# Retimed ScalarE tap slots, and a reworked hand-over of the carry bank between ScalarE, VectorE and TensorE

A Trainium2 kernel in raw Bass, reviewed for correctness before it was run.

## The reference

~~~python
import numpy as np
import jax
import jax.numpy as jnp
def _softmax(x, axis=-1):
    return jax.nn.softmax(x, axis=axis)
def _gelu(x):
    return jax.nn.gelu(x, approximate=True)
def _silu(x):
    return jax.nn.silu(x)
def _sigmoid(x):
    return jax.nn.sigmoid(x)
def _layernorm(x, axis=-1, eps=1e-05):
    m = jnp.mean(x, axis=axis, keepdims=True)
    v = jnp.var(x, axis=axis, keepdims=True)
    return (x - m) / jnp.sqrt(v + eps)
def _scatter_add(tgt, idx, src, axis=0):
    return tgt.at[idx].add(src)
def _segment_sum(src, seg, n):
    return jax.ops.segment_sum(src, seg, n)
kernel_name = 'mk_cond_resid_d1_seqx_r2_9e0c90'
def setup_inputs(seed: int=0):
    np.random.seed(seed)
    _w = jnp.asarray
    def _rec_inputs():
        import jax
        import jax.numpy as jnp
        _rk = jax.random.key(seed)
        x = -0.0003929 + 0.9999 * jax.random.normal(jax.random.fold_in(_rk, 1), (2, 2048, 512), jnp.float32)
        _lenS = 2048 - jax.random.randint(jax.random.fold_in(_rk, 7), (2,), 0, max(1, 2048 // 4) + 1, jnp.int32)
        _lenS2 = 2048 - jax.random.randint(jax.random.fold_in(_rk, 8), (2,), 0, max(1, 2048 // 4) + 1, jnp.int32)
        cond_2048 = 0.00782532 + 1.00527 * jax.random.normal(jax.random.fold_in(_rk, 11), (2, 1024), jnp.float32)
        return (x, cond_2048)
    x, cond_2048 = _rec_inputs()
    def _L0_cond_setup():
        import jax, jax.numpy as jnp
        import numpy as np
        B, S, D_MODEL, D_INNER, D_STATE = (4, 2048, 512, 1024, 16)
        key = jax.random.key(seed)
        ks = jax.random.split(key, 12)
        inp = {'x': jax.random.normal(ks[0], (B, S, D_MODEL), jnp.float32), 't_emb': jax.random.normal(ks[1], (B, D_INNER), jnp.float32), 'W_in': jax.random.normal(ks[2], (2 * D_INNER, D_MODEL), jnp.float32) * 0.02, 'W_conv': jax.random.normal(ks[3], (D_INNER, 1, 4), jnp.float32) * 0.1, 'b_conv': jnp.zeros((D_INNER,), jnp.float32), 'ln_g': jnp.ones((D_INNER,), jnp.float32), 'ln_b': jnp.zeros((D_INNER,), jnp.float32), 'W_xproj': jax.random.normal(ks[4], (3 * D_STATE, D_INNER), jnp.float32) * 0.02, 'W_dt': jax.random.normal(ks[5], (D_STATE, D_STATE), jnp.float32) * 0.01, 'b_dt': jax.random.uniform(ks[6], (D_STATE,), jnp.float32) * 0.1, 'A_log': jax.random.normal(ks[7], (D_STATE,), jnp.float32) * 0.1, 'D': jnp.ones((D_INNER,), jnp.float32) * 0.1, 'W_out': jax.random.normal(ks[8], (D_MODEL, D_INNER), jnp.float32) * 0.02}
        return inp
    _L0_cond_all = _L0_cond_setup()
    _L0_cond_in = {k: v for k, v in _L0_cond_all.items() if k in ('W_in', 'W_conv', 'b_conv', 'ln_g', 'ln_b', 'W_xproj', 'W_dt', 'b_dt', 'A_log', 'D', 'W_out')}
    del _L0_cond_all
    return {'x': x, 'cond_2048': cond_2048, 'L0_cond_W_in': _L0_cond_in['W_in'], 'L0_cond_W_conv': _L0_cond_in['W_conv'], 'L0_cond_b_conv': _L0_cond_in['b_conv'], 'L0_cond_ln_g': _L0_cond_in['ln_g'], 'L0_cond_ln_b': _L0_cond_in['ln_b'], 'L0_cond_W_xproj': _L0_cond_in['W_xproj'], 'L0_cond_W_dt': _L0_cond_in['W_dt'], 'L0_cond_b_dt': _L0_cond_in['b_dt'], 'L0_cond_A_log': _L0_cond_in['A_log'], 'L0_cond_D': _L0_cond_in['D'], 'L0_cond_W_out': _L0_cond_in['W_out']}
def reference(x, cond_2048, L0_cond_W_in, L0_cond_W_conv, L0_cond_b_conv, L0_cond_ln_g, L0_cond_ln_b, L0_cond_W_xproj, L0_cond_W_dt, L0_cond_b_dt, L0_cond_A_log, L0_cond_D, L0_cond_W_out):
    import jax
    import jax.numpy as jnp
    def _L0_cond_ref(x, t_emb, W_in, W_conv, b_conv, ln_g, ln_b, W_xproj, W_dt, b_dt, A_log, D, W_out):
        import jax, jax.numpy as jnp
        import numpy as np
        B, S, D_MODEL, D_INNER, D_STATE = (4, 2048, 512, 1024, 16)
        d_inner = W_conv.shape[0]
        d_state = A_log.shape[0]
        xr, gate = jnp.split(x @ W_in.T, 2, axis=-1)
        xr = xr + t_emb[:, None, :]
        xc = jax.lax.conv_general_dilated(xr.transpose(0, 2, 1), W_conv, (1,), [(3, 0)], feature_group_count=d_inner, dimension_numbers=('NCH', 'OIH', 'NCH')) + b_conv[None, :, None]
        xc = jax.nn.silu(xc).transpose(0, 2, 1)
        mu = xc.mean(-1, keepdims=True)
        var = xc.var(-1, keepdims=True)
        xn = (xc - mu) / jnp.sqrt(var + 1e-05) * ln_g + ln_b
        Bm, Cm, dt = jnp.split(xn @ W_xproj.T, 3, axis=-1)
        dt = jnp.tanh(dt @ W_dt.T + b_dt) * 0.01
        A = -jnp.tanh(A_log)
        Ad = 1.0 + dt * A
        Bd = Bm * jnp.minimum(jnp.linalg.norm(xn, axis=-1, keepdims=True), 1.0)
        h0 = jnp.zeros((xn.shape[0], d_state, d_inner), xn.dtype)
        def step(h, inputs):
            ad, bd, xt, ct = inputs
            h = jnp.clip(h * ad[:, :, None] + bd[:, :, None] * xt[:, None, :], -10.0, 10.0)
            yt = jnp.einsum('bd,bdh->bh', ct, h)
            return (h, yt)
        _, ys = jax.lax.scan(step, h0, (Ad.transpose(1, 0, 2), Bd.transpose(1, 0, 2), xn.transpose(1, 0, 2), Cm.transpose(1, 0, 2)))
        y = ys.transpose(1, 0, 2) + D * xn
        return y * jax.nn.silu(gate) @ W_out.T
    x = x + _L0_cond_ref(x, cond_2048, L0_cond_W_in, L0_cond_W_conv, L0_cond_b_conv, L0_cond_ln_g, L0_cond_ln_b, L0_cond_W_xproj, L0_cond_W_dt, L0_cond_b_dt, L0_cond_A_log, L0_cond_D, L0_cond_W_out)
    return x
_drawn_inputs = setup_inputs
def setup_inputs(seed=0):
    import zlib
    import numpy as np
    out = dict(_drawn_inputs(seed))
    spreads = {'L0_cond_b_conv': (0.0, 0.1),
     'L0_cond_ln_g': (1.0, 0.2),
     'L0_cond_ln_b': (0.0, 0.1),
     'L0_cond_D': (0.10000000149011612, 0.6)}
    factors = {'L0_cond_W_dt': 8.0, 'L0_cond_b_dt': 8.0, 'L0_cond_A_log': 8.0}
    for name, (base, spread) in spreads.items():
        noise = np.random.default_rng([zlib.crc32(name.encode()), seed]).standard_normal(out[name].shape)
        drawn = base * np.exp(spread * noise) if base else spread * noise
        out[name] = jnp.asarray(drawn.astype(out[name].dtype))
    for name, factor in factors.items():
        out[name] = (out[name] * factor).astype(out[name].dtype)
    return out
~~~

## The kernel before

This version passed the check below.

Parts that the change does not touch are left out, as marked.

~~~python
import numpy as np
import concourse.bass as bass
from concourse import mybir
from contextlib import ExitStack
BATCH, SEQ, DM, DI, NS, TAPS = 2, 2048, 512, 1024, 16, 4
P = 128
DB = DI // P
CB = DM // P
STEPS = BATCH * SEQ // P
SUB = 32
NSUB = P // SUB
NQ = 4
QN = NS // NQ
TILES = DB * NQ
BANK = 512
CLIP = 10.0
WS = 64.0
EPS = 1e-5
RING = 5
AHEAD = 3
LAG = 4
HOLD = 6
TAPRING = 4
def shape_constants():
# ... lines 25 to 28 left out
    sub = np.tile(sub, (NSUB, 1))
# ... lines 30 to 32 left out
    c128 = np.concatenate([np.eye(P, dtype=np.float32), tri, sub, prefix, -prefix, low], axis=1)
    carry = np.zeros((2, NS, NSUB, NS, SUB), np.float16)
    for n in range(NS):
        carry[:, n, 1:, n, :] = 1.0
        carry[:, n, 0, n, 0] = 1.0
    ones = np.ones((1, NSUB * DI), np.float16)
    return {"c128": c128, "carry": carry.reshape(2 * NS, -1), "ones16": ones}
SEMS = """
xT_in xT_high xT_low tap_done conv_part x0_out x0_in bd0_set bd_ready bd_taken bd_copied u0_set u1_set lend_in0 lend_in1 spans_clear w_piece0 w_piece1 w_piece2 w_piece3 w_high w_low
# ... lines 42 to 45 left out
xr_ready xr_taken xt_ready xt_taken z_ready z_taken zT_ready zT_high zT_taken
mb_taken nb_ready nb_taken nbl_taken carry_ready carry_taken lend_set
hend_ready hend_taken yT_taken gate_ready gate_taken
out_ready out_taken
halo_saved conv_taken stats aggr rstd moments z0 zb ad scan_p recip weighted bound32 bound16 bound_all p_kept
norm_in xa xg xn_done xh_done xl_done yT_high squares root nrm nb16 tt_done xd_done y_summed kend_done c_out c_in
y_gated yT_in0 yT_in1 carry16
h1_in0 h1_in1 decay0 h1_high h1_low
""".split()
def build(nc, A, out, scratch, r_dram, c_dram, x0_dram):
    F, H = mybir.dt.float32, mybir.dt.float16
    ALU, ACT = mybir.AluOpType, mybir.ActivationFunctionType
    with ExitStack() as S:
        def sb(name, shape, dt=F):
            return S.enter_context(nc.sbuf_tensor(name, shape, dt))
        sem = {n: S.enter_context(nc.semaphore(n)) for n in SEMS}
        w_in = sb("w_in", [P, 2, CB, 2 * DI], H)
        w_out = sb("w_out", [P, 2, DB, DM], H)
        c128 = sb("c128_sb", [P, 2 * P + SUB + 2 * NSUB + 1])
        at = 0
        parts = []
        for width in (P, P, SUB, NSUB, NSUB, 1):
            parts.append(c128[:, at:at + width])
            at += width
        ident, tri, submask, prefix, neg_prefix, neg_low = parts
        cols = sb("cols_sb", [P, DB, 3 + TAPS + BATCH])
        small = sb("small_sb", [NS, 3 * NS + 2 + P])
        spread = small[:, 3 * NS + 2:]
        row_g = sb("row_g", [P, DI])
        row_b = sb("row_b", [P, DI])
        row_d = sb("row_d", [P, DI])
        gw = sb("gw", [P, DB, 3 * NS])
        sums = sb("sums", [P, 2, 3 * NS])
        conv_b = sb("conv_b", [P, BATCH, DB])
        a01 = sb("a01", [NS, 2])
        halfs = sb("halfs", [P, 2])
        unit = sb("unit", [NS, 1])
        idle = sb("idle", [P, 2])
        xf = sb("xf", [P, CB, P])
        x16 = sb("x16", [P, 2, 2, CB, P], H)
        xr = sb("xr", [P, BATCH, DB, TAPS - 1 + P])
        tap = sb("tap", [P, TAPRING, TAPS, P])
        xcT = sb("xcT", [P, DB, P])
        yT = sb("yT", [P, 2, DB, P], H)
        xc = sb("xc", [P, DI])
        ws = sb("ws", [P, 5, DB])
        xn = sb("xn", [P, 2, DI])
        wx, bw = (xn[:, i, 0:3 * NS * DB].rearrange("p (c m) -> p c m", c=DB) for i in range(2))
        xh = sb("xh", [P, DI], H)
        xl = sb("xl", [P, DI], H)
        st = sb("st", [P, 2, 6])
        mom = sb("mom", [P, 2])
        tiny = sb("tiny", [P, 8])
        z = sb("z", [P, 3 * NS])
        zT = sb("zT", [NS, 2, P])
        ad = sb("ad", [NS, 2, P])
        bd = sb("bd", [NS, 2])
        bd128 = sb("bd128", [P, 2])
        pf = sb("pf", [NS, 2, P])
        p_end = sb("p_end", [NS, 2])
        bc = sb("bc", [NS, 2, 2 * P + NS])
        bnd16 = sb("bnd16", [NS, 2, 2, P], H)
        mT = sb("mT", [P, 2, P])
        nbh = sb("nbh", [P, NS], H)
        nbl = sb("nbl", [P, NS], H)
        bqm = sb("bqm", [P, 2, NSUB, 2, NS], H)
        tth = sb("tth", [P, NS, SUB], H)
        ttl = sb("ttl", [P, NS, SUB], H)
        h1 = sb("h1", [P, P])
        x0 = sb("x0", [P, P])
        lend = sb("lend", [NS, DI])
        lend128 = sb("lend128", [P, 2, P])
        spans = sb("spans", [P, 2, NS * P], H)
        pick = sb("pick", [P, P], H)
        zeros = spans[0:NS, 0, 0:2 * P].bitcast(F)
        h16 = sb("h16", [P, 2, P], H)
        ch = xh
        cc = xl
        xs = sb("xs", [P, 2, NSUB, DI], H)
        ts = sb("ts", [P, 2, NSUB, NS * SUB], H)
        low = sb("low", [P, RING, BANK])
        ks = sb("ks", [P, 2, NS, P])
        kend = sb("kend", [P, 2, NS, DB])
        crep = sb("crep", [P, 2, NS, P])
        prod = sb("prod", [P, HOLD, QN, P])
        gate = sb("gate", [P, DI])
        ones = gate[:, 0:P]
        res = sb("res", [P, DM])
        y1 = sb("y1", [P, BANK])
        y16 = [half.bitcast(H).rearrange("t (a d) -> t a d", a=2) for half in (gate[:, 0:BANK], y1[:])]
        xd = [xc[:, 0:BANK], y1[:]]
        ps_fill = S.enter_context(nc.psum_tensor("ps_fill", [P, RING, BANK], F))
        ps_y = S.enter_context(nc.psum_tensor("ps_y", [P, BANK], F))
        ps_job = S.enter_context(nc.psum_tensor("ps_job", [P, 2, BANK], F))
        def since(eng, name, value):
            if isinstance(value, int) and value <= 0:
                return
            eng.wait_ge(sem[name], value)
        JOBS = [(3, 2, "z", 0, 1, 1, 1), (3, 4, "gate", 0, 0, 2, 0), (6, 1, "hend", 0, -1, 1, 1),
                (7, 1, "yT", 1, -1, 2, 1), (8, 4, "gate", 1, 0, 2, 0),
                (15, 1, "zT", 0, 1, 1, 1), (19, 4, "xr", 0, 2, 2, 0),
                (25, 4, "xr", 1, 2, 2, 0), (19, 1, "bd", 0, 1, 1, 1), (26, 1, "nb", 0, 1, 1, 1),
                (33, 11, "conv", 0, 2, 2, 0), (31, 1, "carry", 0, 1, 2, 1), (36, 1, "carry", 1, 1, 2, 1),
                (39, 1, "yT", 0, 0, 2, 1), (43, 12, "out", 0, -1, 1, 1), (46, 9, "conv", 1, 2, 2, 0),
                (57, 1, "xt", 0, 2, 2, 0), (60, 1, "xt", 1, 2, 2, 0)]
        LAST = {(name, i): first + parts - 1 for first, parts, name, i, *_ in JOBS}
        TAKE = {("z", 0): 5, ("gate", 0): 7, ("hend", 0): 6, ("yT", 1): 8, ("gate", 1): 12,
                ("zT", 0): 15, ("bd", 0): 20, ("xr", 0): 22, ("nb", 0): 26,
                ("xr", 1): 29, ("carry", 0): 31, ("carry", 1): 36, ("conv", 0): 44, ("out", 0): 55,
                ("conv", 1): 55, ("yT", 0): 40, ("xt", 0): 58, ("xt", 1): 62}
        TAP_AT = [24, 28, 30, 34, 38, 40, 43, 46]
        Z_AT = 12
        GATED_AT = (39, 7)
        BANK_OF = {(name, i): b for _, _, name, i, _, _, b in JOBS}
        def exists(k, off):
            return not isinstance(k, int) or 0 <= k + off < STEPS
        def bank_free(pe, k, m):
            kk, mm = k, m
            while True:
                mm -= 1
                if mm < 0:
                    mm += len(JOBS)
                    kk = kk - 1
                    if isinstance(kk, int) and kk < -2:
                        return
                _, _, name, i, off, per, b = JOBS[mm]
                if b == JOBS[m][6] and exists(kk, off):
                    pe.wait_ge(sem[name + "_taken"], (kk + off) * per + i + 1)
                    return
        def steps(body):
            for k in range(-2, STEPS + 1):
                body(k, k % 2)
        staged = [ks[:, h].rearrange("p n t -> p (n t)") for h in range(2)]
        staged += [crep[:, h].rearrange("p n t -> p (n t)") for h in range(2)]
        STAGED = len(staged)
        w_in_dram = A["w_inT"].rearrange("(c p) d -> p c d", p=P)
        w_out_dram = A["w_outT"].rearrange("(h c p) d -> p h c d", p=P, h=2)
        pieces = [(w_in_dram[:, c], w_in[:, 0, c], w_in[:, 1, c]) for c in range(CB)]
        for g in range(2):
            part = slice(g * DB // 2, (g + 1) * DB // 2)
            pieces.append((w_out_dram[:, g], w_out[:, 0, part], w_out[:, 1, part]))
        def staged_like(n, piece):
            flat = staged[n % STAGED]
            return flat if len(piece.shape) == 2 else flat.rearrange("p (c d) -> p c d", d=piece.shape[2])
        N_CONST = 16 * 5
        N_FIXED = 16 * 5
        N_ONES = 16 * 2
        N_XSTACK = 16 * 3 * NSUB
        N_STACK = 16 * (3 * NSUB + NSUB - 1)
        N_BOUND = 16 * 3
        N_H1 = 16 * 2
        N_YT = 16 * 2
        def first_chunk(j):
            return isinstance(j, int) and j < BATCH
        def pair(k, p, off):
            q = (p + off) % 2
            return (k + off - q) // 2 + 1
        block = S.enter_context(nc.Block())
        @block.sync
        def _(sp):
            for dst, src in ((c128[:], A["c128"]), (cols[:], A["cols"]),
                             (wx, A["wxT"].rearrange("(c p) m -> p c m", p=P)), (small[:], A["small"]),
                             (lend[:], A["wx_dt"])):
                sp.dma_start(dst, src).then_inc(sem["const_in"], 16)
            def load_piece(n):
                src = pieces[n][0]
                sp.dma_start(staged_like(n, src), src).then_inc(sem[f"w_piece{n % STAGED}"], 16)
            for n in range(STAGED):
                load_piece(n)
            xT_dram = A["xT"].rearrange("b (c p) t -> b p c t", p=P)
            x_dram = A["x"]
            def later_loads():
                loads = []
                for i, row in enumerate((row_g, row_b, row_d)):
                    loads.append((row[:], A["rows"][i:i + 1].broadcast_to([P, DI])))
                for p in range(2):
                    carry = A["carry"].rearrange("r (j c) -> r j c", j=NSUB)
                    loads.append((ts[96:128, p], carry))
                for dst, src in loads:
                    sp.dma_start(dst, src).then_inc(sem["fixed_in"], 16)
                for n in range(STAGED, len(pieces)):
                    sp.wait_ge(sem["w_high"], n - STAGED + 1)
                    sp.wait_ge(sem["w_low"], n - STAGED + 1)
                    load_piece(n)
            def turn(j, i):
                sp.wait_ge(sem["yT_taken"], 2 * j + i + 1)
                since(sp, "out_ready", j)
                for a in range(2):
                    sp.dma_start(yT[:, a, 4 * i:4 * i + 4, :], y16[i][:, a], transpose=True
                                 ).then_inc(sem[f"yT_in{i}"], 16)
            def body(k, p):
                def chunk(off):
                    b = (p + off) % 2
                    c = (k + off - b) // 2 if isinstance(k, int) else (k + (off - b)) // 2
                    return b, c
                if exists(k, 2):
                    b, c = chunk(2)
                    since(sp, "xT_high", k + 2)
                    since(sp, "xT_low", k + 2)
                    sp.dma_start(xf[:], xT_dram[b, :, :, bass.ds(c * P, P)]).then_inc(sem["xT_in"], 16)
                if isinstance(k, int) and k == -2:
                    later_loads()
                if exists(k, -1):
                    b, c = chunk(-1)
                    if not (isinstance(k, int) and k < 2):
                        sp.wait_ge(sem[f"out_done{p}"], 16 * ((k - p) // 2))
                    sp.dma_start(res[:], x_dram[b, bass.ds(c * P, P), :]).then_inc(sem["res_in"], 16)
                if exists(k, 1):
                    j, pn = k + 1, (p + 1) % 2
                    xstack, stack = sem[f"xstack_in{pn}"], sem[f"stack_in{pn}"]
                    since(sp, "filled", TILES * k)
                    sp.wait_ge(sem["xn_done"], j + 1)
                    sp.wait_ge(sem["xh_done"], j + 1)
                    since(sp, "x0_in", 16 * j)
                    sp.dma_start(x0_dram, xn[0:1, pn]).then_inc(sem["x0_out"], 16)
                    for jj in range(NSUB):
                        a = SUB * jj
                        sp.dma_start(xs[0:SUB, pn, jj], xh[a:a + SUB]).then_inc(xstack, 16)
                        sp.dma_start(xs[SUB:2 * SUB, pn, jj], xh[a:a + SUB]).then_inc(xstack, 16)
                    sp.wait_ge(sem["x0_out"], 16 * (j + 1))
                    since(sp, "bd_taken", j)
                    sp.dma_start(x0[:], x0_dram.broadcast_to([NS, DI])).then_inc(sem["x0_in"], 16)
                if exists(k, -1):
                    turn(k - 1, 1)
                if exists(k, 1):
                    sp.wait_ge(sem["xl_done"], j + 1)
                    for jj in range(NSUB):
                        a = SUB * jj
                        sp.dma_start(xs[2 * SUB:3 * SUB, pn, jj], xl[a:a + SUB]).then_inc(xstack, 16)
                if exists(k, 1):
                    sp.wait_ge(sem["weighted"], j + 1)
                    if isinstance(k, int) and k == -1:
                        sp.wait_ge(sem["w_low"], CB)
                        sp.wait_ge(sem["w_high"], CB)
# ... lines 280 to 304 left out
                    for jj in range(NSUB):
                        a = SUB * jj
                        for r, half in ((0, tth), (SUB, ttl), (2 * SUB, tth)):
                            lead = 0 if r == 2 * SUB else 1
                            sp.dma_start(ts[r + lead:r + SUB, pn, jj],
                                         half[a + lead:a + SUB].rearrange("s n t -> s (n t)")).then_inc(stack, 16)
                    sp.wait_ge(sem["lend_set"], 2 * j + 2)
                    if exists(k, -1):
                        sp.wait_ge(sem["hend_taken"], k)
# ... lines 314 to 335 left out
        def _(pe):
# ... lines 337 to 352 left out
            PASSES = ((0, 0), (0, 1), (1, 0))
            def job(k, p, m, part):
                _, parts, name, i, off, per, bank = JOBS[m]
                if not exists(k, off) or name == "yT":
                    return
                j = k + off
                q = (p + off) % 2
                ps = ps_job[:, bank]
                half = slice(i * BANK, (i + 1) * BANK)
# ... lines 362 to 395 left out
                elif name == "nb":
                    last = mm(ps[:, 0:P + NS], bc[:, q, 0:P], bc[:, q, P:2 * P + NS], start=True, stop=True)
                elif name == "carry":
                    for a, b in PASSES:
                        last = mm(ps, bqm[:, a].rearrange("s j d n -> s (j d n)"), (xh, xl)[b][:, half],
# ... lines 401 to 414 left out
            def inputs(j, q, name, i):
# ... lines 416 to 424 left out
                elif name == "nb":
                    pe.wait_ge(sem["weighted"], j + 1)
                elif name == "carry":
                    pe.wait_ge(sem["nb_taken"], j + 1)
                    pe.wait_ge(sem["nbl_taken"], j + 1)
# ... lines 430 to 506 left out
        def _(act):
# ... lines 508 to 523 left out
            def side(k, p, point):
                def take(name, i, off, per):
                    act.wait_ge(sem[name + "_ready"], (k + off) * per + i + 1)
                def at(name, off, per=2):
                    return [i for i in range(per) if TAKE[name, i] == point and exists(k, off)]
                if point == 60 and exists(k, 2):
                    j, q = k + 2, p
# ... lines 531 to 601 left out
                for i in at("xr", 2):
# ... lines 603 to 608 left out
                    act_fn(xr[:, p, part, TAPS - 1:], bank("xr", i).rearrange("d (e t) -> d e t", e=4),
                           ACT.Identity, scale=1 / WS).then_inc(sem["xr_taken"], 1)
                if point in TAP_AT and exists(k, 2):
                    d = TAP_AT.index(point)
                    act.wait_ge(sem["xr_taken"], 2 * (k + 2) + d // 4 + 1)
                    since(act, "conv_part", DB * (k + 2) + d + 1 - TAPRING)
# ... lines 615 to 624 left out
                for i in at("xt", 2):
                    take("xt", i, 2, 2)
                    since(act, "z_ready", k + 2)
                    copy(xcT[:, 4 * i:4 * i + 4, :], bank("xt", i).rearrange("d (e t) -> d e t", e=4)
                         ).then_inc(sem["xt_taken"], 1)
                for i in at("carry", 1):
                    take("carry", i, 1, 2)
                    act.wait_ge(sem[f"xstack_in{1 - p}"], N_XSTACK * pair(k, p, 1))
                    half = slice(i * BANK, (i + 1) * BANK)
                    copy(ch[:, half], bank("carry", i)).then_inc(sem["carry16"], 1)
                    if exists(k, 0):
                        act.wait_ge(sem[f"lend_in{p}"], 16 * pair(k, p, 0))
                    copy(lend[:, half], bank("carry", i)[0:NS]).then_inc(sem["lend_set"], 1)
                if point == 27 and exists(k, 1):
                    act.wait_ge(sem["nb16"], 2 * (k + 2))
# ... lines 640 to 668 left out
        def _(dve):
# ... lines 670 to 708 left out
                dve.wait_ge(sem["w_high"], n + 1)
                _, high, low = pieces[n]
                stt(low, staged_like(n, low), WS, high, ALU.mult, ALU.subtract).then_inc(sem["w_low"], 1)
            for n in range(CB):
                split_low(n)
            def bank(name, i=0):
                return ps_job[:, BANK_OF[name, i]]
            def side(k, p, point):
                j, q = k + 1, (p + 1) % 2
                if point == 48 and exists(k, 2):
                    dve.wait_ge(sem["conv_taken"], 2 * (k + 2) + 1)
                    since(dve, "aggr", k + 2)
                    nc.vector.bn_stats(st[:, 0], xc[:, 0:BANK]).then_inc(sem["stats"], 1)
                if point == 57 and exists(k, 2):
                    j2 = k + 2
                    dve.wait_ge(sem["conv_taken"], 2 * (j2 + 1))
                    since(dve, "squares", j2)
                    nc.vector.bn_stats(st[:, 1], xc[:, BANK:]).then_inc(sem["stats"], 1)
                    dve.wait_ge(sem["stats"], 2 * (j2 + 1))
                    nc.vector.memset(tiny[:, 7:8], 0.0)
                    nc.vector.bn_aggr(mom[:], st[:].rearrange("p a b -> p (a b)")).then_inc(sem["aggr"], 1)
                    dve.wait_ge(sem["aggr"], j2 + 1)
                    since(dve, "z_taken", j2)
                    tsc(tiny[:, 0:1], mom[:, 1:2], EPS, None, ALU.add)
                    tsc(tiny[:, 2:3], mom[:, 0:1], -1.0, None, ALU.mult).then_inc(sem["norm_in"], 1)
                if point == 58 and exists(k, 2):
                    dve.wait_ge(sem["norm_in"], k + 3)
                    dve.wait_ge(sem["rstd"], k + 3)
                    tsc(tiny[:, 3:4], tiny[:, 2:3], tiny[:, 1:2], None, ALU.mult).then_inc(sem["moments"], 1)
                if point == TAKE["z", 0] and exists(k, 1):
                    dve.wait_ge(sem["z_ready"], j + 1)
                    stt(bank("z")[:, 0:3 * NS], sums[:, 0, :], tiny[:, 2:3], bank("z")[:, 0:3 * NS], ALU.mult, ALU.add
                        ).then_inc(sem["z0"], 1)
                    since(dve, "zT_ready", j)
                    dve.wait_ge(sem["z0"], j + 1)
                    stt(z[:], bank("z")[:, 0:3 * NS], tiny[:, 1:2], sums[:, 1, :], ALU.mult, ALU.add
                        ).then_inc(sem["z_taken"], 1)
                if point == TAKE["hend", 0] and exists(k, -1):
                    dve.wait_ge(sem["hend_ready"], k)
                    dve.wait_ge(sem[f"lend_in{1 - p}"], 16 * pair(k, p, -1))
                    if exists(k, 0):
                        dve.wait_ge(sem["h1_high"], k + 1)
                        dve.wait_ge(sem["h1_low"], k + 1)
                    stt(h1[:], lend128[:, 1 - p], -1.0, bank("hend")[:, 0:P], ALU.mult, ALU.add
                        ).then_inc(sem["hend_taken"], 1)
                for i in range(2):
                    if point != TAKE["yT", i] + 1 or not exists(k, -i):
                        continue
                    dve.wait_ge(sem["yT_high"], 2 * (k - i) + i + 1)
                    stt(y16[i][:, 1], bank("yT", i), 1.0, y16[i][:, 0], ALU.mult, ALU.subtract
                        ).then_inc(sem["yT_taken"], 1)
                if point == TAKE["out", 0] and exists(k, -1):
                    dve.wait_ge(sem["out_ready"], k)
                    dve.wait_ge(sem["res_in"], 16 * k)
                    stt(res[:], bank("out"), 1 / WS, res[:], ALU.mult, ALU.add).then_inc(sem["out_taken"], 1)
                if point == 17 and exists(k, 1):
                    dve.wait_ge(sem["ad"], j + 1)
                    since(dve, "p_kept", j)
                    nc.vector.tensor_tensor_scan(pf[:, 1, 1:], ad[:, 0, 1:], zeros[:, 1:], 1.0,
                                                 ALU.mult, ALU.add).then_inc(sem["scan_p"], 1)
                if point == TAKE["bd", 0] and exists(k, 1):
                    u = bank("bd")[:, P:2 * P]
                    dve.wait_ge(sem["bd_ready"], j + 1)
                    dve.wait_ge(sem["x0_in"], 16 * (j + 1))
                    nc.vector.tensor_copy(bd128[:], bank("bd")[:, 0:2]).then_inc(sem["bd_copied"], 1)
                    dve.wait_ge(sem["bd_copied"], j + 1)
                    tsc(u, x0[:], bd128[:, 0:1], None, ALU.mult).then_inc(sem["u0_set"], 1)
                    dve.wait_ge(sem["u0_set"], j + 1)
                    if first_chunk(j):
                        since(dve, "h1_high", j)
                        since(dve, "h1_low", j)
                    else:
                        dve.wait_ge(sem["hend_taken"], k)
                        stt(u, h1[:], bd128[:, 1:2], u, ALU.mult, ALU.add).then_inc(sem["u1_set"], 1)
                        dve.wait_ge(sem["u1_set"], j + 1 - BATCH)
                    tsc(h1[:], u, CLIP, -CLIP, ALU.min, ALU.max).then_inc(sem["bd_taken"], 1)
                if point == 18 and exists(k, 1):
                    dve.wait_ge(sem["scan_p"], j + 1)
                    nc.vector.reciprocal(pf[:, 0], pf[:, 1]).then_inc(sem["recip"], 1)
                if point == 19 and exists(k, 1):
                    dve.wait_ge(sem["recip"], j + 1)
                    since(dve, "c_out", 16 * (j - 1))
                    tt(bc[:, q, 0:2 * P], zT[:].rearrange("n e t -> n (e t)"), pf[:].rearrange("n e t -> n (e t)"),
                       ALU.mult).then_inc(sem["weighted"], 1)
                if point == TAKE["nb", 0] and exists(k, 1):
                    dve.wait_ge(sem["nb_ready"], j + 1)
                    b = bank("nb")
                    since(dve, "tt_done", 2 * j)
                    since(dve, "nbl_taken", j)
                    tsc(nbh[:], b[:, P:P + NS], -1.0, None, ALU.mult).then_inc(sem["nb16"], 1)
                    dve.wait_ge(sem["nb16"], 2 * j + 1)
                    stt(nbl[:], b[:, P:P + NS], -1.0, nbh[:], ALU.mult, ALU.subtract).then_inc(sem["nb16"], 1)
                    since(dve, "flipped", TILES * k)
                    tt(mT[:, q], b[:, 0:P], tri, ALU.mult).then_inc(sem["mb_taken"], 1)
                    since(dve, "carry_ready", 2 * j)
                    for jj in range(NSUB):
                        last = tsc(bqm[:, 0, jj], b[:, P:P + NS].rearrange("s (o n) -> s o n", o=1).broadcast_to([P, 2, NS]),
                                   neg_prefix[:, jj:jj + 1], None, ALU.mult)
                    last.then_inc(sem["nb_taken"], 1)
                for i in range(2):
                    if point != TAKE["carry", i] + 1 or not exists(k, 1):
                        continue
                    half = slice(i * BANK, (i + 1) * BANK)
                    dve.wait_ge(sem["carry16"], 2 * j + i + 1)
                    dve.wait_ge(sem[f"xstack_in{q}"], N_XSTACK * pair(k, p, 1))
                    dve.wait_ge(sem["lend_set"], 2 * j + i + 1)
                    stt(cc[:, half], ch[:, half], neg_low, bank("carry", i), ALU.mult, ALU.add
                        ).then_inc(sem["carry_taken"], 1)
            def gated(k, p, i):
                half = slice(i * BANK, (i + 1) * BANK)
                dve.wait_ge(sem["flipped"], TILES * k + TILES // 2 * (i + 1))
                dve.wait_ge(sem["xd_done"], 2 * k + i + 1)
                bank_free(dve, k + i, [job[2:4] for job in JOBS].index(("yT", i)))
                tt(bank("yT", i), ps_y[:], xd[i], ALU.add).then_inc(sem["y_summed"], 1)
                dve.wait_ge(sem["gate_taken"], 2 * k + i + 1)
                dve.wait_ge(sem["y_summed"], 2 * k + i + 1)
                tt(bank("yT", i), bank("yT", i), gate[:, half], ALU.mult).then_inc(sem["y_gated"], 1)
            def body(k, p):
                def scan(s):
                    u, q = divmod(s, NQ)
                    g = TILES * k + s
                    dve.wait_ge(sem["bounded"], g + 1)
                    since(dve, "weighed", g - 2 * NQ + 1)
                    if q == 0:
                        since(dve, "kend_done", DB * k + u - 1)
                    nc.vector.tensor_tensor_scan(ks[:, u % 2, QN * q:QN * (q + 1)].rearrange("d n t -> d (n t)"),
                                                 low[:, g % RING], ps_fill[:, g % RING], 0.0,
                                                 ALU.max, ALU.min).then_inc(sem["scanned"], 1)
                for s in range(TILES):
                    if exists(k, 0) and s == 0:
                        scan(0)
                    if exists(k, 0) and s + 1 < TILES:
                        scan(s + 1)
                    for point in (2 * s, 2 * s + 1):
                        if point == GATED_AT[0] and exists(k, 0):
                            gated(k, p, 0)
                        if point == GATED_AT[1] and exists(k, -1):
                            gated(k - 1, 1 - p, 1)
                        side(k, p, point)
                if isinstance(k, int) and k == -1:
                    for n in range(CB, len(pieces)):
                        split_low(n)
                    dve.wait_ge(sem["w_low"], len(pieces))
            steps(body)
        @block.gpsimd
        def _(pool):
            tt, tsc = nc.gpsimd.tensor_tensor, nc.gpsimd.tensor_scalar
            pool.wait_ge(sem["const_in"], N_CONST)
            pool.wait_ge(sem["prep"], 1)
            def body(k, p):
                j, q = k + 1, (p + 1) % 2
                for s in range(TILES):
                    if exists(k, 0):
                        weigh(k, p, s)
                    if k == -2 and s == 28:
                        pool.wait_ge(sem["fixed_in"], N_FIXED)
                    if s == 28 and exists(k, 2):
                        pool.wait_ge(sem["norm_in"], k + 3)
                        since(pool, "z_taken", k + 2)
                        since(pool, "xa", k + 2)
                        tt(tiny[:, 1:2], tiny[:, 0:1], halfs[:, 0:1], ALU.pow).then_inc(sem["rstd"], 1)
                    if s == 30 and exists(k, 2):
                        pool.wait_ge(sem["xa"], k + 3)
                        tt(xn[:, p], xn[:, p], row_g[:], ALU.mult).then_inc(sem["xg"], 1)
                    if s == 31 and exists(k, 2):
                        pool.wait_ge(sem["xg"], k + 3)
                        tt(xn[:, p], xn[:, p], row_b[:], ALU.add).then_inc(sem["xn_done"], 1)
                    if s == 11 and exists(k, 0):
                        if exists(k, 1):
                            pool.wait_ge(sem["xa"], k + 2)
                        pool.wait_ge(sem["xn_done"], k + 1)
                        since(pool, "yT_in1", N_YT * k)
                        for i in range(2):
                            half = slice(i * BANK, (i + 1) * BANK)
                            tt(xd[i], xn[:, p, half], row_d[:, half], ALU.mult).then_inc(sem["xd_done"], 1)
                    if s == 3 and exists(k, 1):
                        pool.wait_ge(sem["squares"], j + 1)
                        tt(tiny[:, 5:6], tiny[:, 4:5], halfs[:, 1:2], ALU.pow).then_inc(sem["root"], 1)
                        pool.wait_ge(sem["root"], j + 1)
                        carrier(p)
                        tsc(tiny[:, 6:7], tiny[:, 5:6], 1.0, 0.0, ALU.min, ALU.max).then_inc(sem["nrm"], 1)
                    if s == 7 and exists(k, 1):
                        pool.wait_ge(sem["xh_done"], j + 1)
                        since(pool, f"stack_in{1 - q}", N_STACK * pair(k, p, 0))
                        tt(xl[:], xn[:, q], xh[:], ALU.subtract).then_inc(sem["xl_done"], 1)
                    if s == 6 and exists(k, 2):
                        pool.wait_ge(sem["xT_high"], k + 3)
                        tt(x16[:, p, 1], xf[:], x16[:, p, 0], ALU.subtract).then_inc(sem["xT_low"], 1)
                    if s == 16 and exists(k, 1):
                        pool.wait_ge(sem["h1_high"], j + 1)
                        tt(h16[:, 1], h1[:], h16[:, 0], ALU.subtract).then_inc(sem["h1_low"], 1)
                    if s == 13 and exists(k, 1):
                        pool.wait_ge(sem["bound16"], j + 1)
                        tt(bnd16[:, 1, :, 1:], ad[:, :, 1:], bnd16[:, 0, :, 1:], ALU.subtract).then_inc(sem["bound_all"], 1)
                    if s in (14, 18) and exists(k, 1):
                        h = s // 4 - 3
                        pool.wait_ge(sem["nb16"], 2 * (j + 1))
                        since(pool, f"stack_in{1 - q}", N_STACK * pair(k, p, 0))
                        m = submask.rearrange("s (o t) -> s o t", o=1).broadcast_to([P, NS, SUB])
                        src, dst = ((nbh, tth), (nbl, ttl))[h]
                        tt(dst[:], src[:].rearrange("s (n o) -> s n o", o=1).broadcast_to([P, NS, SUB]), m,
                           ALU.mult).then_inc(sem["tt_done"], 1)
            def carrier(p):
                tt(idle[:, p:p + 1], halfs[:, 0:1], halfs[:, 1:2], ALU.mult)
            def weigh(k, p, i):
                g = TILES * k + i
                u, q = divmod(i, NQ)
                part = slice(q * QN, (q + 1) * QN)
                if i == 0:
                    pool.wait_ge(sem["c_in"], 16 * (k + 1))
                pool.wait_ge(sem["scanned"], g + 1)
# ... lines 920 to 922 left out
_OUT = "out_dram"
def kernel(x, cond_2048, L0_cond_W_in, L0_cond_W_conv, L0_cond_b_conv, L0_cond_ln_g, L0_cond_ln_b,
# ... lines 925 to 948 left out
    for name, a in arrays.items():
        a = np.ascontiguousarray(a)
        ins[f"in_{name}"] = a
        aps[name] = nc.dram_tensor(f"in_{name}", a.shape, mybir.dt.from_np(a.dtype), kind="ExternalInput").ap()
    out = nc.dram_tensor(_OUT, (BATCH, SEQ, DM), mybir.dt.float32, kind="ExternalOutput").ap()
    scratch = nc.dram_tensor("bounds_dram", (2, NSUB, NS, SUB), mybir.dt.float16, kind="Internal").ap()
    r_dram = nc.dram_tensor("spans_dram", (2, NS, P), mybir.dt.float16, kind="Internal").ap()
    c_dram = nc.dram_tensor("c_dram", (1, NS * P), mybir.dt.float32, kind="Internal").ap()
    x0_dram = nc.dram_tensor("x0_dram", (1, DI), mybir.dt.float32, kind="Internal").ap()
# ... lines 958 to 961 left out
~~~

## The change

The change spreads the convolution taps on ScalarE over later slots, so that they follow the PE's use of the four-deep tap ring and sit after the two carry takes. It also removes a VectorE stall. VectorE no longer waits for ScalarE's `lend` copy before computing `cc`, and the PSUM bank's next user waits in `bank_free` for both `carry_taken` and `lend_set`.

~~~diff
--- before.py
+++ after.py
@@ -152,9 +152,9 @@
         TAKE = {("z", 0): 5, ("gate", 0): 7, ("hend", 0): 6, ("yT", 1): 8, ("gate", 1): 12,
                 ("zT", 0): 15, ("bd", 0): 20, ("xr", 0): 22, ("nb", 0): 26,
                 ("xr", 1): 29, ("carry", 0): 31, ("carry", 1): 36, ("conv", 0): 44, ("out", 0): 55,
                 ("conv", 1): 55, ("yT", 0): 40, ("xt", 0): 58, ("xt", 1): 62}
-        TAP_AT = [24, 28, 30, 34, 38, 40, 43, 46]
+        TAP_AT = [24, 28, 32, 37, 39, 41, 44, 47]
         Z_AT = 12
         GATED_AT = (39, 7)
         BANK_OF = {(name, i): b for _, _, name, i, _, _, b in JOBS}
         def exists(k, off):
@@ -170,8 +170,10 @@
                         return
                 _, _, name, i, off, per, b = JOBS[mm]
                 if b == JOBS[m][6] and exists(kk, off):
                     pe.wait_ge(sem[name + "_taken"], (kk + off) * per + i + 1)
+                    if name == "carry":
+                        pe.wait_ge(sem["lend_set"], (kk + off) * per + i + 1)
                     return
         def steps(body):
             for k in range(-2, STEPS + 1):
                 body(k, k % 2)
@@ -810,9 +812,8 @@
                         continue
                     half = slice(i * BANK, (i + 1) * BANK)
                     dve.wait_ge(sem["carry16"], 2 * j + i + 1)
                     dve.wait_ge(sem[f"xstack_in{q}"], N_XSTACK * pair(k, p, 1))
-                    dve.wait_ge(sem["lend_set"], 2 * j + i + 1)
                     stt(cc[:, half], ch[:, half], neg_low, bank("carry", i), ALU.mult, ALU.add
                         ).then_inc(sem["carry_taken"], 1)
             def gated(k, p, i):
                 half = slice(i * BANK, (i + 1) * BANK)
~~~

## The check

The check is the build for the chip, then a run in the instruction-level simulator with its race detector on. The run must end, and the outputs must be finite and agree with the reference within bounds. The ways it can end:

A. it passes
B. a data race: two accesses to the same memory (SBUF, PSUM or DRAM) that nothing orders, a PSUM bank conflict among them
C. a semaphore race: a wait that different increments can meet, or an increment or clear that is not ordered with a wait and can change what the wait sees
D. deadlock or hang: instructions wait on each other for ever, whether the build finds the cycle, the simulator stops, or the run times out
E. NaN or inf turns up in an output or on the way
F. wrong values: finite, but they differ from the reference by more than the check allows
G. a read of memory that was never written or still holds another tile's data, or an access out of bounds
H. the build refuses the kernel: no space, an operand or instruction that the hardware rules do not allow, or a check of the builder such as low-precision accumulation
I. the chip stops the program with an error

## The review, before the run

**Carry bank, readers against the next writer.** The PE writes `bank("carry", i)`. ScalarE reads it twice, into `ch` and into `lend`, and VectorE reads it once into `cc`. Before the change, `carry_taken` implied that the `lend` copy had ended. Now `bank_free` adds `pe.wait_ge(sem["lend_set"], (kk + off) * per + i + 1)`.
- With k=0, j=1: carry 1 on the PE waits for `carry_taken` >= 3 and `lend_set` >= 3.
- `gated` for yT 0 calls `bank_free(dve, ...)` and waits for 4 and 4.
- At k=-1 there is no yT or out job, so z of step 0 walks back to carry 1 and waits for 2 and 2.
- ScalarE increments `lend_set` twice per chunk, so the counts match. No write can overtake the `lend` read.

**Carry bank, reader against reader.** ScalarE runs `copy(ch[:, half], bank("carry", i)).then_inc(sem["carry16"], 1)`. After a `lend_in` wait, normally met long before, it runs `copy(lend[:, half], bank("carry", i)[0:NS])`.

VectorE now waits only for `carry16` and `xstack_in`, then runs `stt(cc[:, half], ch[:, half], neg_low, bank("carry", i), ...)`. `carry16` fires on the first copy, so nothing orders the second copy against the `stt`. The `lend` copy reads partitions 0–15 and all 512 columns. The `stt` reads partitions 0–127 of the same columns. Both use quadrant 0 of one bank, from two engines.

The Trainium skill's PSUM page says two engines on one bank and quadrant at once collide, with ScalarE-read against VectorE-read included, and that colliding readers mostly get wrong data. The removed `dve.wait_ge(sem["lend_set"], 2 * j + i + 1)` was the only order between the two. The new wait in `bank_free` protects only the next writer.

Overlap is likely. By the skill's cost table the `lend` copy takes about (172+512)/1.2 = 570 ns, and the `stt` about (120+512)/0.96 = 658 ns. Where VectorE used to stall on `lend_set`, it now starts inside that copy. The other visible double reader, yT, stays ordered by `yT_high`.

What remains open is whether the detector counts two reads of one bank as a conflict, or only pairs with a write.

**Other uses of the lost order.** SP still waits for `lend_set` >= 2j+2 before it sends `lend`. VectorE reads `lend128` after its own `lend_in` wait. `cc` aliases `xl`, and both `xstack_in` and the `carry16` chain remain. ScalarE's overwrite of `lend` still waits for `lend_in`. These are safe.

**Taps.** `TAP_AT` keeps eight increasing points.
- Taps 0–3 (24, 28, 32, 37) come after the xr 0 take at 22. Taps 4–7 (39, 41, 44, 47) come after the xr 1 take at 29. The `xr_taken` wait also stands.
- Taps 4–7 reuse ring slots after `conv_part` for taps 0–3. Moving them later only eases that wait.
- On the PE side, conv 0 spans slots 33–43 and conv 1 spans 46–54. Tap 3 at 37 precedes the conv 0 take at 44, and tap 7 at 47 precedes the conv 1 take at 55.
- A cycle would need PE conv work before carry 1 (slot 36) to need tap 3, now issued after ScalarE's carry 1 take at 36. By slot 36 only 4 of 11 parts have run, which should not reach tap 3. The conv part split is not shown, so this is inferred.

**Deadlock on `lend_set`.** The PE formerly waited for it through `carry_taken`. The direct wait adds no new dependency.

**Semaphores.** Only ScalarE is seen incrementing `lend_set`, and the waits are monotone.

**Shapes and numerics.** No operand, dtype or layout changes, and no buffer gains an unwritten read.

Least trusted place: the `stt` on `bank("carry", i)`, unordered with ScalarE's `lend` copy.

A 0.40, B 0.51, C 0.02, D 0.04, E 0.005, F 0.01, G 0.005, H 0.005, I 0.005

Forecast: B

## The result

The version failed with a data race.

~~~text
PsumBankConflict: PSUM bank conflict (core 0): DVE READ(ps_job) and the earlier Activation READ(ps_job) both use PSUM bank 7, partitions 0-31, and nothing orders them: the earlier instruction is Activation instruction #77 and engine DVE is only synchronized with Activation instructions through #76. Two engines may not access one 2048-byte PSUM bank within the same 32-partition quadrant at the same time, reads included and whether or not their bytes overlap (here partitions 0-15 on Activation and 0-127 on DVE): the bank is one single-ported RAM per partition and the hardware does not arbitrate. On trn2 the NEFF runs to completion and NRT reports TRAINIUM_NC_ERROR_TYPE_PSUM_COLLISION (NRT_EXEC_COMPLETED_WITH_ERR, code 1004), a colliding read can return corrupted data and a colliding Activation or DVE write is mostly dropped; measured for every pairing of a PE write, an Activation read or write and a DVE read or write in one block, clean across quadrants and across banks. Order the two with a semaphore wait, or put them on different banks. (neuron-cc's scheduler fences such pairs, in a pass concourse does not run; Tile serializes the accesses to each PSUM bank.)
Prior Instruction I-23360 : ACT TensorCopy out=[dt.float32@lend_set:[[1024, 16], [1, 512]]] in=[dt.float32@ps_job_set+512:[[1024, 16], [1, 512]]]  update:S[lend_set]++1
Current Instruction I-30482 : DVE TensorScalarPtr wait:S[xstack_in0]>=192 out=[dt.float16@xl_set:[[1024, 128], [1, 512]]] in=[dt.float16@xh_set:[[1024, 128], [1, 512]], dt.float32@c128_sb_set+296:[[297, 128], [1, 1]], dt.float32@ps_job_set+512:[[1024, 128], [1, 512]]] op0=AluOpType.mult reverse0=False op1=AluOpType.add reverse1=False apply_transpose=False is_tensor_scalar_addr=False is_scalar_tensor_tensor=True is_tensor_tensor_scan=False negate_second_output=False  update:S[carry_taken]++1
~~~

## The repair

A later version passed the same check. Against the failing version:

~~~diff
--- before.py
+++ after.py
@@ -147,38 +147,37 @@
                 (25, 4, "xr", 1, 2, 2, 0), (19, 1, "bd", 0, 1, 1, 1), (26, 1, "nb", 0, 1, 1, 1),
                 (33, 11, "conv", 0, 2, 2, 0), (31, 1, "carry", 0, 1, 2, 1), (36, 1, "carry", 1, 1, 2, 1),
                 (39, 1, "yT", 0, 0, 2, 1), (43, 12, "out", 0, -1, 1, 1), (46, 9, "conv", 1, 2, 2, 0),
                 (57, 1, "xt", 0, 2, 2, 0), (60, 1, "xt", 1, 2, 2, 0)]
         LAST = {(name, i): first + parts - 1 for first, parts, name, i, *_ in JOBS}
         TAKE = {("z", 0): 5, ("gate", 0): 7, ("hend", 0): 6, ("yT", 1): 8, ("gate", 1): 12,
                 ("zT", 0): 15, ("bd", 0): 20, ("xr", 0): 22, ("nb", 0): 26,
                 ("xr", 1): 29, ("carry", 0): 31, ("carry", 1): 36, ("conv", 0): 44, ("out", 0): 55,
                 ("conv", 1): 55, ("yT", 0): 40, ("xt", 0): 58, ("xt", 1): 62}
-        TAP_AT = [24, 28, 32, 37, 39, 41, 44, 47]
+        TAP_AT = [24, 28, 33, 38, 40, 42, 44, 47]
         Z_AT = 12
         GATED_AT = (39, 7)
         BANK_OF = {(name, i): b for _, _, name, i, _, _, b in JOBS}
         def exists(k, off):
             return not isinstance(k, int) or 0 <= k + off < STEPS
         def bank_free(pe, k, m):
             kk, mm = k, m
             while True:
                 mm -= 1
                 if mm < 0:
                     mm += len(JOBS)
                     kk = kk - 1
                     if isinstance(kk, int) and kk < -2:
                         return
                 _, _, name, i, off, per, b = JOBS[mm]
                 if b == JOBS[m][6] and exists(kk, off):
-                    pe.wait_ge(sem[name + "_taken"], (kk + off) * per + i + 1)
-                    if name == "carry":
-                        pe.wait_ge(sem["lend_set"], (kk + off) * per + i + 1)
+                    freed = "lend_set" if name == "carry" else name + "_taken"
+                    pe.wait_ge(sem[freed], (kk + off) * per + i + 1)
                     return
         def steps(body):
             for k in range(-2, STEPS + 1):
                 body(k, k % 2)
         staged = [ks[:, h].rearrange("p n t -> p (n t)") for h in range(2)]
         staged += [crep[:, h].rearrange("p n t -> p (n t)") for h in range(2)]
         STAGED = len(staged)
         w_in_dram = A["w_inT"].rearrange("(c p) d -> p c d", p=P)
         w_out_dram = A["w_outT"].rearrange("(h c p) d -> p h c d", p=P, h=2)
@@ -628,18 +627,23 @@
                     take("xt", i, 2, 2)
                     since(act, "z_ready", k + 2)
                     copy(xcT[:, 4 * i:4 * i + 4, :], bank("xt", i).rearrange("d (e t) -> d e t", e=4)
                          ).then_inc(sem["xt_taken"], 1)
                 for i in at("carry", 1):
                     take("carry", i, 1, 2)
                     act.wait_ge(sem[f"xstack_in{1 - p}"], N_XSTACK * pair(k, p, 1))
                     half = slice(i * BANK, (i + 1) * BANK)
                     copy(ch[:, half], bank("carry", i)).then_inc(sem["carry16"], 1)
+                for i in range(2):
+                    if point != TAKE["carry", i] + 1 or not exists(k, 1):
+                        continue
+                    half = slice(i * BANK, (i + 1) * BANK)
+                    act.wait_ge(sem["carry_taken"], 2 * (k + 1) + i + 1)
                     if exists(k, 0):
                         act.wait_ge(sem[f"lend_in{p}"], 16 * pair(k, p, 0))
                     copy(lend[:, half], bank("carry", i)[0:NS]).then_inc(sem["lend_set"], 1)
                 if point == 27 and exists(k, 1):
                     act.wait_ge(sem["nb16"], 2 * (k + 2))
                     since(act, "carry_ready", 2 * (k + 1))
                     for jj in range(NSUB):
                         last = act_fn(bqm[:, 1, jj], nbl[:].rearrange("s (o n) -> s o n", o=1).broadcast_to([P, 2, NS]),
                                       ACT.Identity, scale=prefix[:, jj:jj + 1])
~~~

## Which parts matter

Each of these was run through the same check:

- only the part of the repair at lines 156 to 156 (from `TAP_AT = [24, 28, 32, 37, 39, 41, 44, 47]`) of the failing version: failed with a data race, as before
- only the part of the repair at lines 173 to 175 (from `pe.wait_ge(sem[name + "_taken"], (kk + off) * per + i + 1)`) of the failing version: failed with a data race, as before
- only the part of the repair at lines 637 to 637 (from `if exists(k, 0):`) of the failing version: passed the check

## Why

**The fault.** The bank of each carry half is read three times per half. ScalarE reads it twice in a row, for `copy(ch[:, half], bank("carry", i)).then_inc(sem["carry16"], 1)` and `copy(lend[:, half], bank("carry", i)[0:NS]).then_inc(sem["lend_set"], 1)`. VectorE reads it once, in `stt(cc[:, half], ch[:, half], neg_low, bank("carry", i), ALU.mult, ALU.add`.

The change deleted `dve.wait_ge(sem["lend_set"], 2 * j + i + 1)`. VectorE kept the `carry16` wait, which the first copy satisfies. Nothing then ordered the second copy against the `stt`. The wait added in `bank_free` holds back only the next writer of the bank, not this reader.

**How the message comes about.**
- `ps_fill` has five banks, `ps_y` one and `ps_job` two. Both carry jobs have bank index 1, which is `ps_job_set+512`, bank 7.
- The VectorE instruction waits for `xstack_in0` >= 192. `N_XSTACK` is 16\*3\*4 = 192, so `pair(k, p, 1)` is 1 with parity 0. That gives k = -1, j = 0.
- `lend_set` and `xl_set` carry no column offset, so i = 0: the first carry half of chunk 0.
- In that trip `exists(k, 0)` is false, so ScalarE has no `lend_in` wait between its two copies.
- "engine DVE is only synchronized with Activation instructions through #76" fits `carry16` on the `ch` copy. Instruction #77 is the `lend` copy, as its `lend_set` update shows.
- ScalarE uses partitions 0–15 and VectorE 0–127, so both use quadrant 0.

**What the repair does.** The run of the part at line 637 alone passed, so it is the cure. It moves the `lend` copy to the point after the take and puts `act.wait_ge(sem["carry_taken"], 2 * (k + 1) + i + 1)` before it. The `stt` itself increments `carry_taken`, and 2\*(k+1)+i+1 equals 2j+i+1. The three reads are now a chain: `ch` copy, `stt`, `lend` copy. This orders the accesses for real rather than quieting the checker. VectorE still does not wait for the `lend` copy before its `stt`, so the aim of the change survives.

**What does not matter.**
- The `TAP_AT` edit alone still raced. It has no part in the order of these reads.
- The `bank_free` edit alone still raced. It replaces two waits by one on `lend_set`. With the moved copy this loses nothing, because `lend_set` can only come after `carry_taken`. Without the moved copy, `lend_set` does not imply that the `stt` has ended, so by the printed code that edit would also leave the PE's carry 1 write unordered against carry 0's `stt`. The run shows only that a race remained.

Putting the deleted VectorE wait back should also cure it. The version before the change had that wait and passed. Putting it back with the new taps is not run.

**Not settled.** The runs do not show why the taps moved again, nor how often the two reads would overlap in time.

## On a chip

Yes, it would do harm whenever the two reads overlap: the Trainium skill's page "PSUM — Partial Sum Buffer" reports that a ScalarE read and a VectorE read in one bank and quadrant raise `PSUM_COLLISION`, with status 1004, and that colliding readers mostly get wrong data. The tool message names the same error and says that a colliding read can return corrupted data. No chip run of this kernel is shown, so the overlap itself is inferred from the code.

## The review in hindsight

The forecast was right. The deciding step was: "`carry16` fires on the first copy, so nothing orders the second copy against the `stt`." It came from listing every reader of the bank and asking which instruction each remaining wait stands for. The review then saw that the new wait in `bank_free` "protects only the next writer". Bank, engines, partitions and the two instructions all match the tool's message.

One detail was loose. The review put the `lend` copy "After a `lend_in` wait, normally met long before". In the trip that failed, k = -1, that wait does not exist, since `exists(k, 0)` is false and the two copies are adjacent. This did not affect the conclusion.

The 0.40 left on a pass came from the doubt over whether the detector counts two reads of one bank. Nothing in the code could settle that. The run did: the message says "reads included".

## What to carry to other kernels

When a wait on a PSUM bank is moved from a reader to the next writer, list all readers of the bank and check that readers on different engines are still ordered among themselves. Two reads by different engines in one bank and 32-partition quadrant at the same time conflict even though neither changes the data. When one engine reads a bank twice, check which of the two reads the semaphore stands for: a wait met by the first says nothing of the second. Where the readers are chained, each waiting for the one before, check that the bank's next user waits for the last one.
